# A change to a kernel

A Trainium2 kernel in Tile for eight cores. Each change is traced through the code before it is run; then its result is given, and at the end why.

## The inputs

From the reference program:

~~~python
kernel_name = 'mk_macaron_d1_jaxref_r8_3621d6'
_drawn_inputs = setup_float32
def setup_float32(seed: int=0):
    np.random.seed(seed)
    _w = jnp.asarray
    def _L0_attn_setup():
        import jax, jax.numpy as jnp
        import numpy as np
        B, N, DE, H, DH = (2, 128, 128, 16, 64)
        DK = H * DH
        MIN_EXP = -30.0
        EPS = 0.0001
        key = jax.random.key(0)
        ks = jax.random.split(key, 8)
        def g(i, shape, sc=1.0):
            return jax.random.normal(ks[i], shape, jnp.float32) * sc
        freqs = 10000.0 ** (-np.arange(DH // 2, dtype=np.float64) / (DH // 2))
        omega = jnp.asarray(np.tile(freqs[None, :], (H, 1)), jnp.float32)
        return {'x': g(0, (B, N, DE)), 'Wq': g(1, (DE, 2 * DK), 1.0 / np.sqrt(DE)), 'Wk': g(2, (DE, 2 * DK), 1.0 / np.sqrt(DE)), 'Wv': g(3, (DE, 2 * DK), 1.0 / np.sqrt(DE)), 'Wo': g(4, (2 * DK, DE), 1.0 / np.sqrt(2 * DK)), 'omega': omega, 'mu_raw': g(5, (H,)) - 2.0, 'sigma_raw': g(6, (H,)), 'eta_raw': jnp.ones((H,), jnp.float32), 'gamma_raw': jnp.ones((H,), jnp.float32), 'tau': jnp.ones((H,), jnp.float32), 'nu_raw': jnp.ones((H,), jnp.float32) * 4.0}
    _L0_attn_in = _L0_attn_setup()
    def _L0_ffn_setup():
        import jax, jax.numpy as jnp
        import numpy as np
        B, S, D = (4, 256, 128)
        E, K = (8, 2)
        H = 176
        key = jax.random.key(0)
        kx, kr, k1, k2, k3 = jax.random.split(key, 5)
        s = 0.02
        return {'x': jax.random.normal(kx, (B, S, D), dtype=jnp.float32), 'w_router': jax.random.normal(kr, (E, D), dtype=jnp.float32) * s, 'w1': jax.random.normal(k1, (E, D, H), dtype=jnp.float32) * s, 'w2': jax.random.normal(k2, (E, H, D), dtype=jnp.float32) * s, 'w3': jax.random.normal(k3, (E, D, H), dtype=jnp.float32) * s}
    _L0_ffn_in = _L0_ffn_setup()
    _d = {'L0_attn_x': _L0_attn_in['x'], 'L0_attn_Wq': _L0_attn_in['Wq'], 'L0_attn_Wk': _L0_attn_in['Wk'], 'L0_attn_Wv': _L0_attn_in['Wv'], 'L0_attn_Wo': _L0_attn_in['Wo'], 'L0_attn_omega': _L0_attn_in['omega'], 'L0_attn_mu_raw': _L0_attn_in['mu_raw'], 'L0_attn_sigma_raw': _L0_attn_in['sigma_raw'], 'L0_attn_eta_raw': _L0_attn_in['eta_raw'], 'L0_attn_gamma_raw': _L0_attn_in['gamma_raw'], 'L0_attn_tau': _L0_attn_in['tau'], 'L0_attn_nu_raw': _L0_attn_in['nu_raw'], 'L0_ffn_w_router': _L0_ffn_in['w_router'], 'L0_ffn_w1': _L0_ffn_in['w1'], 'L0_ffn_w2': _L0_ffn_in['w2'], 'L0_ffn_w3': _L0_ffn_in['w3']}
    _x0 = _d['L0_attn_x']
    _d['L0_attn_x'] = jax.random.normal(jax.random.fold_in(jax.random.key(0), 1), (8, 512, 128), dtype=_x0.dtype)
    del _x0
    return _d
def setup_float32(seed=0):
    import zlib
    import numpy as np
    out = dict(_drawn_inputs(seed))
    spreads = {'L0_attn_eta_raw': (1.0, 0.6),
     'L0_attn_gamma_raw': (1.0, 0.6),
     'L0_attn_tau': (1.0, 0.2),
     'L0_attn_nu_raw': (4.0, 0.6)}
    factors = {'L0_ffn_w_router': 8.0, 'L0_ffn_w1': 8.0, 'L0_ffn_w2': 8.0, 'L0_ffn_w3': 8.0}
    for name, (base, spread) in spreads.items():
        noise = np.random.default_rng([zlib.crc32(name.encode()), seed]).standard_normal(out[name].shape)
        drawn = base * np.exp(spread * noise) if base else spread * noise
        out[name] = jnp.asarray(drawn.astype(out[name].dtype))
    for name, factor in factors.items():
        out[name] = (out[name] * factor).astype(out[name].dtype)
    return out
def setup_inputs():
    return {k: jnp.asarray(v).astype(jnp.bfloat16) for k, v in setup_float32(0).items()}
~~~

## The kernel

This version passes the check below. Lines that stand in the diff are not repeated here, as marked.

~~~python
import math
import concourse.bass as bass
import concourse.tile as tile
from concourse import mybir
A = mybir.ActivationFunctionType
O = mybir.AluOpType
F32, BF, F32R, I32 = mybir.dt.float32, mybir.dt.bfloat16, mybir.dt.float32r, mybir.dt.int32
GROUPS = [list(range(8))]
C8 = ("core_a", "core_b", "hbm")
NG = 4
MAGIC = 12582912.0
TWO_PI = 2.0 * math.pi
PI_HI = 6.28125
PI_LO = TWO_PI - PI_HI
def input_shard_spec():
    spec = {"L0_attn_x": (None, C8, None), "L0_attn_omega": (C8, None)}
    for n in ("mu_raw", "sigma_raw", "eta_raw", "gamma_raw", "tau", "nu_raw"):
        spec["L0_attn_" + n] = (C8,)
    return spec
def kernel(tc, ins, outs):
    nc = tc.nc
    V, S, P, T = nc.vector, nc.scalar, nc.gpsimd, nc.tensor
# ... lines 23 to 32 stand in the diff
        pm = es.enter_context(tc.tile_pool(name="pm", bufs=2, space=bass.MemoryType.PSUM))
        py = es.enter_context(tc.tile_pool(name="py", bufs=1, space=bass.MemoryType.PSUM))
        def mmt(shape, dtype=F32, name="mm"):
            return pm.tile(shape, dtype, name=name, tag="mm")
        xb = cst.tile([128, NG, 128], BF, name="xb")
        xflat = x[:, :, :].rearrange("(g b) f d -> (b f) g d", g=NG)
        for g in range(NG):
# ... lines 40 to 51 stand in the diff
        w1 = cst.tile([128, 8, 176], BF, name="w1")
# ... lines 53 to 59 stand in the diff
        wkk = cst.tile([128, 2, 128], BF, name="wkk")
        wv = cst.tile([128, 2, 128], BF, name="wv")
        wo = cst.tile([128, 2, 128], BF, name="wo")
        for t, n in ((wq, "Wq"), (wkk, "Wk"), (wv, "Wv")):
            nc.sync.dma_start(out=t[:], in_=ins["L0_attn_" + n][:, :].rearrange("d (c k) -> d c k", c=2)[:, :, bass.ds(pid * 128, 128)])
        nc.sync.dma_start(out=wo[:], in_=ins["L0_attn_Wo"][:, :].rearrange("(c k) d -> k c d", c=2)[bass.ds(pid * 128, 128), :, :])
        identf = cst.tile([128, 128], F32, name="identf")
        identb = cst.tile([128, 128], BF, name="identb")
        P.memset(identf[:], 0.0)
        P.affine_select(out=identf[:], in_=identf[:], pattern=[[-1, 128]], compare_op=O.not_equal, fill=1.0, base=0, channel_multiplier=1)
        V.tensor_copy(identb[:], identf[:])
        mask = cst.tile([128, 128], F32, name="mask")
        P.memset(mask[:], 0.0)
        P.affine_select(out=mask[:], in_=mask[:], pattern=[[-1, 128]], compare_op=O.is_ge, fill=-1e20, base=0, channel_multiplier=1)
        sel = cst.tile([128, 2, 2], BF, name="sel")
        V.memset(sel[:], 0.0)
# ... lines 76 to 91 stand in the diff
        S.activation(em[:], pf[:, 0, :], A.Exp, scale=-1.0)
        V.tensor_scalar(em[:], em[:], 1.0, None, O.add)
        mu = cst.tile([128, 2], F32, name="mu")
        V.reciprocal(mu[:], em[:])
        V.tensor_scalar(mu[:], mu[:], 1e-4, None, O.add)
        sp = cst.tile([128, 4, 2], F32, name="sp")
        ab = cst.tile([128, 4, 2], F32, name="ab")
        S.activation(ab[:], pf[:, 1:5, :], A.Abs)
        S.activation(ab[:], ab[:], A.Exp, scale=-1.0)
        S.activation(ab[:], ab[:], A.Ln, bias=1.0)
        V.scalar_tensor_tensor(out=sp[:], in0=pf[:, 1:5, :], scalar=0.0, in1=ab[:], op0=O.max, op1=O.add)
        rmu = cst.tile([128, 2], F32, name="rmu")
        V.reciprocal(rmu[:], mu[:])
        nA = cst.tile([128, 2], F32, name="nA")
        V.scalar_tensor_tensor(out=nA[:], in0=sp[:, 0, :], scalar=-0.5, in1=rmu[:], op0=O.mult, op1=O.mult)
        AB = cst.tile([128, 2], F32, name="AB")
        V.tensor_tensor(out=AB[:], in0=sp[:, 1, :], in1=sp[:, 2, :], op=O.add)
        V.tensor_tensor(out=AB[:], in0=AB[:], in1=nA[:], op=O.subtract)
        nlnu = cst.tile([128, 2], F32, name="nlnu")
        S.activation(nlnu[:], sp[:, 3, :], A.Ln)
        V.tensor_scalar(nlnu[:], nlnu[:], -1.0, None, O.mult)
        coef = cst.tile([128, 2], F32, name="coef")
        V.tensor_scalar(coef[:], sp[:, 3, :], 64.0, -0.5, O.add, O.mult)
        V.tensor_tensor(out=coef[:], in0=coef[:], in1=pf[:, 5, :], op=O.mult)
        cz = cst.tile([128, 2], F32, name="cz")
        V.tensor_scalar(cz[:], coef[:], 0.0, -1e-12, O.is_equal, O.mult)
        V.tensor_tensor(out=coef[:], in0=coef[:], in1=cz[:], op=O.add)
        rc = cst.tile([128, 2], F32, name="rc")
        V.reciprocal(rc[:], coef[:])
        rc32 = cst.tile([128, 2], F32, name="rc32")
        V.tensor_scalar(rc32[:], rc[:], -32.0, None, O.mult)
        nmu = cst.tile([128, 2], F32, name="nmu")
        V.tensor_scalar(nmu[:], mu[:], -1.0, None, O.mult)
# ... lines 125 to 134 stand in the diff
            e2 = wk1.tile([128, 512], F32, name="e2")
            S.activation(e2[:], cl[:, 0, :], A.Exp, scale=2.0)
            lv = wk1.tile([128, 512], F32, name="lv")
            S.activation(lv[:], e2[:], A.Ln, scale=nA[:, hs], bias=AB[:, hs])
# ... lines 139 to 254 stand in the diff
                for j, (w, scl) in enumerate(((wq, 1.0), (wkk, -2.0))):
# ... lines 256 to 262 stand in the diff
                    J = 2 * half + k
                    T.matmul(p1[:, 256 * k : 256 * k + 256], xt[:, 128 * J : 128 * J + 128], M[:])
# ... lines 265 to 270 stand in the diff
                    for c in range(2):
# ... lines 272 to 277 stand in the diff
                    P.tensor_tensor(
                        out=DG[:, h, j, :, :],
                        in0=identf[:].unsqueeze(1).to_broadcast([128, 4, 128]),
# ... lines 281 to 350 stand in the diff
~~~

## The check

Each version is built for the chip and then run in the instruction-level simulator with its race detector on. The run must end, and the outputs must be finite and agree with the reference within bounds. A version can fail by a data race, a semaphore race, a deadlock, NaN or inf, wrong values, a read of memory that it has not written, or a refusal by the build. The simulator fills memory that was never written with NaN and refuses most reads of bytes that still belong to an earlier tile. Tile gives a tile its slot at its first write; tiles of one tag take their slots in the order in which the code first writes them, while other ready work may be reordered; a deadlock over slots is found when the kernel is built.

## Change 1, to the kernel above

~~~diff
--- before.py
+++ after.py
@@ -23,10 +23,13 @@
     out = outs[0]
     x = ins["L0_attn_x"]
     from contextlib import ExitStack
+    ACT = mybir.EngineType.Activation
     with ExitStack() as es:
+        es.enter_context(tc.manual_schedule(engines={ACT, mybir.EngineType.PE}))
         cst = es.enter_context(tc.tile_pool(name="cst", bufs=1))
         wk = es.enter_context(tc.tile_pool(name="wk", bufs=2))
         wk1 = es.enter_context(tc.tile_pool(name="wk1", bufs=1))
+        fw = es.enter_context(tc.tile_pool(name="fw", bufs=1))
         wk3 = es.enter_context(tc.tile_pool(name="wk3", bufs=3))
         px = es.enter_context(tc.tile_pool(name="px", bufs=3, space=bass.MemoryType.PSUM))
         pt = es.enter_context(tc.tile_pool(name="pt", bufs=2, space=bass.MemoryType.PSUM))
@@ -40,12 +43,12 @@
             nc.sync.dma_start(out=xb[:, g, :], in_=x[2 * g : 2 * g + 2, :, :].rearrange("b f d -> (b f) d"))
         prm = cst.tile([128, 6, 2], BF, name="prm")
         for k, n in enumerate(("mu_raw", "sigma_raw", "eta_raw", "gamma_raw", "nu_raw", "tau")):
-            nc.scalar.dma_start(out=prm[:, k, :], in_=ins["L0_attn_" + n][:].unsqueeze(0).to_broadcast([128, 2]))
+            nc.sync.dma_start(out=prm[:, k, :], in_=ins["L0_attn_" + n][:].unsqueeze(0).to_broadcast([128, 2]))
         omb = cst.tile([128, 1], BF, name="omb")
         om_d = ins["L0_attn_omega"]
         for h in range(2):
             for s in range(2):
-                nc.scalar.dma_start(out=omb[64 * h + 32 * s : 64 * h + 32 * s + 32, 0:1], in_=om_d[h, :].unsqueeze(1))
+                nc.sync.dma_start(out=omb[64 * h + 32 * s : 64 * h + 32 * s + 32, 0:1], in_=om_d[h, :].unsqueeze(1))
         wrT_b = cst.tile([128, 8], BF, name="wrT_b")
         wr_b = cst.tile([8, 128], BF, name="wr_b")
         nc.sync.dma_start(out=wr_b[:], in_=ins["L0_ffn_w_router"][:, :])
@@ -53,7 +56,7 @@
         w3 = cst.tile([128, 8, 176], BF, name="w3")
         w2 = cst.tile([128, 11, 128], BF, name="w2")
         nc.sync.dma_start(out=w1[:], in_=ins["L0_ffn_w1"][:, :, :].rearrange("e d h -> d e h"))
-        nc.scalar.dma_start(out=w3[:], in_=ins["L0_ffn_w3"][:, :, :].rearrange("e d h -> d e h"))
+        nc.sync.dma_start(out=w3[:], in_=ins["L0_ffn_w3"][:, :, :].rearrange("e d h -> d e h"))
         nc.sync.dma_start(out=w2[:], in_=ins["L0_ffn_w2"][:, :, :].rearrange("e h d -> (e h) d").rearrange("(c p) d -> p c d", p=128))
         pid = nc.sync.partition_id()
         wq = cst.tile([128, 2, 128], BF, name="wq")
@@ -76,16 +79,140 @@
         for h in range(2):
             V.memset(sel[64 * h : 64 * h + 64, 0, h : h + 1], 1.0)
             V.memset(sel[64 * h : 64 * h + 64, 1, h : h + 1], 0.25)
-        io = cst.tile([128, 3, 512], I32, name="io")
+        io = wk.tile([128, 3, 512], I32, name="io", tag="DG")
         P.iota(io[:, 0, :], pattern=[[-1, 512]], base=384, channel_multiplier=1)
         P.iota(io[:, 1, :], pattern=[[1, 512]], base=0, channel_multiplier=-1)
         P.iota(io[:, 2, :], pattern=[[1, 512]], base=0, channel_multiplier=0)
-        dtf = cst.tile([128, 3, 512], F32, name="dtf")
-        S.activation(dtf[:], io[:], A.Abs)
+        dtf = wk.tile([128, 3, 512], F32, name="dtf", tag="DG")
         ps = mmt([128, 8], BF)
         T.transpose(ps[:], wr_b[:], identb[0:8, 0:8])
         wrT = cst.tile([128, 8], F32, name="wrT")
         V.tensor_copy(wrT[:], ps[:])
+        eps = cst.tile([128, 1], F32, name="eps")
+        V.memset(eps[:], 1e-5)
+        mhalf = cst.tile([128, 1], F32, name="mhalf")
+        V.memset(mhalf[:], -0.5)
+        ebase = cst.tile([128, 8], F32, name="ebase")
+        V.memset(ebase[:], math.e)
+        def layernorm(src, dst):
+            st = wk.tile([128, 6], F32, name="ln_st")
+            mv = wk.tile([128, 2], F32, name="ln_mv")
+            V.bn_stats(out=st[:], in_=src)
+            V.bn_aggr(out=mv[:], in_=st[:])
+            rs = wk.tile([128, 1], F32, name="ln_rs")
+            V.tensor_scalar(rs[:], mv[:, 1:2], 1e-5, None, O.add)
+            P.tensor_tensor(out=rs[:], in0=rs[:], in1=mhalf[:], op=O.pow)
+            V.tensor_scalar(dst, src, mv[:, 0:1], rs[:], O.subtract, O.mult)
+        def ffn_route(src, xdt, pool_exp, tag):
+            xn = wk.tile([128, 128], F32, name="f_xn")
+            layernorm(src, xn[:])
+            pT = mmt([128, 128])
+            T.transpose(pT[:], xn[:], identf[:])
+            xTf = wk.tile([128, 128], F32, name="f_xTf")
+            xTb = fw.tile([128, 128], xdt, name="f_xTb" + tag)
+            V.tensor_copy(xTf[:], pT[:])
+            V.tensor_copy(xTb[:], pT[:])
+            pl = mmt([128, 8])
+            T.matmul(pl[:], xTf[:], wrT[:])
+            lg = wk.tile([128, 8], F32, name="f_lg")
+            V.tensor_copy(lg[:], pl[:])
+            top = wk.tile([128, 8], F32, name="f_top")
+            V.max(top[:], lg[:])
+            ex = wk.tile([128, 8], F32, name="f_ex")
+            sm = wk.tile([128, 1], F32, name="f_sm")
+            if pool_exp:
+                df = wk.tile([128, 8], F32, name="f_df")
+                V.tensor_scalar(df[:], lg[:], top[:, 0:1], None, O.subtract)
+                P.tensor_tensor(out=ex[:], in0=ebase[:], in1=df[:], op=O.pow)
+                V.reduce_sum(out=sm[:], in_=ex[:], axis=mybir.AxisListType.X)
+            else:
+                nm = wk.tile([128, 1], F32, name="f_nm")
+                V.tensor_scalar(nm[:], top[:, 0:1], -1.0, None, O.mult)
+                S.activation(ex[:], lg[:], A.Exp, bias=nm[:], accum_out=sm[:])
+            V.reciprocal(sm[:], sm[:])
+            gt = fw.tile([128, 8], F32, name="f_gt" + tag)
+            V.scalar_tensor_tensor(out=gt[:], in0=lg[:], scalar=top[:, 1:2], in1=ex[:], op0=O.is_ge, op1=O.mult)
+            V.tensor_scalar(gt[:], gt[:], sm[:], 0.5, O.mult, O.mult)
+            return xTb, gt
+        def ffn_experts(src, xTb, gt, wa, wb, dst):
+            hg = wk.tile([128, 1408], BF, name="f_hg")
+            for c in range(4):
+                pg = mmt([128, 352])
+                T.matmul(pg[:], xTb[:], wa[:, 2 * c : 2 * c + 2, :].rearrange("p e h -> p (e h)"))
+                sg = wk.tile([128, 352], F32, name="f_sg")
+                S.activation(sg[:], pg[:], A.Silu)
+                pu = mmt([128, 352])
+                T.matmul(pu[:], xTb[:], wb[:, 2 * c : 2 * c + 2, :].rearrange("p e h -> p (e h)"))
+                for e in range(2):
+                    V.scalar_tensor_tensor(
+                        out=hg[:, 352 * c + 176 * e : 352 * c + 176 * e + 176],
+                        in0=pu[:, 176 * e : 176 * e + 176],
+                        scalar=gt[:, 2 * c + e : 2 * c + e + 1],
+                        in1=sg[:, 176 * e : 176 * e + 176],
+                        op0=O.mult,
+                        op1=O.mult,
+                    )
+            hT = wk.tile([128, 11, 128], BF, name="f_hT")
+            for lo, hi in ((0, 8), (8, 11)):
+                ph = mmt([128, 128 * (hi - lo)], BF)
+                for c in range(lo, hi):
+                    T.transpose(ph[:, 128 * (c - lo) : 128 * (c - lo) + 128], hg[:, 128 * c : 128 * c + 128], identb[:])
+                V.tensor_copy(hT[:, lo:hi, :].rearrange("p c t -> p (c t)"), ph[:])
+            po = mmt([128, 128])
+            for c in range(11):
+                T.matmul(po[:], hT[:, c, :], w2[:, c, :], start=(c == 0), stop=(c == 10))
+            V.tensor_tensor(out=dst, in0=po[:], in1=src, op=O.add)
+        def exchange(dst, src, **pat):
+            with tc.collective(replica_groups=GROUPS, shared_outs=[dst], sems=1) as cc:
+                inc = cc.remote_dma_broadcast_einops(dst, src, remote_sem=cc.sems[0], **pat)
+                cc.wait_inc(cc.sems[0], inc, acquire=[dst])
+        w1r = cst.tile([128, 8, 176], F32R, name="w1r")
+        w3r = cst.tile([128, 8, 176], F32R, name="w3r")
+        S.copy(w1r[:], w1[:])
+        S.copy(w3r[:], w3[:])
+        x1 = cst.tile([128, NG, 128], F32, name="x1")
+        xT = [cst.tile([128, 2, 8, 64], BF, name=f"xT{g}") for g in range(NG)]
+        S.preload_act_table_set("natural_log_exp_and_others")
+        routed = [ffn_route(xb[:, g, :], F32R, False, str(g)) for g in range(NG)]
+        S.preload_act_table_set("silu_and_others")
+        for g in range(NG):
+            ffn_experts(xb[:, g, :], *routed[g], w1r, w3r, x1[:, g, :])
+            xn = wk.tile([128, 128], BF, name="a_xn")
+            layernorm(x1[:, g, :], xn[:])
+            pT = mmt([128, 128], BF)
+            T.transpose(pT[:], xn[:], identb[:])
+            mine = wk.tile([128, 2, 64], BF, name="a_mine")
+            V.tensor_copy(mine[:].rearrange("p b f -> p (b f)"), pT[:])
+            exchange(xT[g][:], mine[:], repeat="R p b f -> S p b R f")
+        S.activation(dtf[:], io[:], A.Abs)
+        M = cst.tile([128, 256], BF, name="M")
+        psv = mmt([128, 256], BF)
+        for c in range(2):
+            T.transpose(psv[:, 128 * c : 128 * c + 128], wv[:, c, :], identb[:])
+        wvT = cst.tile([128, 2, 128], BF, name="wvT")
+        V.tensor_copy(wvT[:].rearrange("p c d -> p (c d)"), psv[:])
+        psM = [mmt([128, 128]) for _ in range(2)]
+        for h in range(2):
+            r = slice(64 * h, 64 * h + 64)
+            for c in range(2):
+                T.matmul(psM[h][:], wvT[r, c, :], wo[r, c, :], start=(c == 0), stop=(c == 1))
+            V.tensor_copy(M[:, 128 * h : 128 * h + 128], psM[h][:])
+        om = cst.tile([128, 1], F32, name="om")
+        V.tensor_copy(om[:], omb[:])
+        for h in range(2):
+            V.tensor_scalar(om[64 * h + 32 : 64 * h + 64, :], om[64 * h + 32 : 64 * h + 64, :], -1.0, None, O.mult)
+        CS = cst.tile([128, 2, 512], BF, name="CS")
+        ang = wk1.tile([128, 2, 512], F32, name="ang", tag="M1")
+        rn = wk1.tile([128, 2, 512], F32, name="rn", tag="M2")
+        V.tensor_scalar(ang[:, 1, :], dtf[:, 2, :], om[:], None, O.mult)
+        V.tensor_scalar(ang[:, 0, :], dtf[:, 2, :], om[:], math.pi / 2, O.mult, O.add)
+        V.tensor_scalar(rn[:], ang[:], 1.0 / TWO_PI, MAGIC, O.mult, O.add)
+        V.tensor_scalar(rn[:], rn[:], -MAGIC, None, O.add)
+        V.scalar_tensor_tensor(out=ang[:], in0=rn[:], scalar=-PI_HI, in1=ang[:], op0=O.mult, op1=O.add)
+        V.scalar_tensor_tensor(out=ang[:], in0=rn[:], scalar=-PI_LO, in1=ang[:], op0=O.mult, op1=O.add)
+        V.tensor_scalar(ang[:], ang[:], 3.1415925, -3.1415925, O.min, O.max)
+        S.activation(CS[:], ang[:], A.Sin)
+        S.preload_act_table_set("natural_log_exp_and_others")
         pf = cst.tile([128, 6, 2], F32, name="pf")
         V.tensor_copy(pf[:], prm[:])
         em = cst.tile([128, 2], F32, name="em")
@@ -125,10 +252,11 @@
         EK = cst.tile([128, 2, 512], F32R, name="EK")
         EI = cst.tile([128, 2, 512], F32R, name="EI")
         RT = cst.tile([128, 2, 512], F32, name="RT")
+        RA = cst.tile([128, 2, 512], F32, name="RA")
         TT = cst.tile([128, 2, 512], F32, name="TT")
         for h in range(2):
             hs = slice(h, h + 1)
-            cl = wk1.tile([128, 2, 512], F32, name="cl")
+            cl = wk1.tile([128, 2, 512], F32, name="cl", tag="SQ")
             V.tensor_scalar(cl[:], dtf[:, 0:2, :], nmu[:, hs], -30.0, O.mult, O.max)
             S.activation(EK[:, h, :], cl[:, 1, :], A.Exp)
             S.activation(EI[:, h, :], cl[:, 0, :], A.Exp, scale=-1.0)
@@ -139,116 +267,12 @@
             V.tensor_tensor(out=e2[:], in0=cl[:, 0, :], in1=lv[:], op=O.subtract)
             S.activation(RT[:, h, :], e2[:], A.Exp, bias=nlnu[:, hs])
             V.tensor_scalar(TT[:, h, :], lv[:], rc32[:, hs], None, O.mult)
+            V.tensor_copy(RA[:, h, 0:128], RT[:, h, 384:512])
+            V.tensor_copy(RA[:, h, 128:512], RT[:, h, 128:512])
             V.scalar_tensor_tensor(out=TT[:, h, 384:512], in0=mask[:], scalar=rc[:, hs], in1=TT[:, h, 384:512], op0=O.mult, op1=O.add)
-        om = cst.tile([128, 1], F32, name="om")
-        V.tensor_copy(om[:], omb[:])
-        for h in range(2):
-            V.tensor_scalar(om[64 * h + 32 : 64 * h + 64, :], om[64 * h + 32 : 64 * h + 64, :], -1.0, None, O.mult)
-        CS = cst.tile([128, 2, 512], BF, name="CS")
-        ang = cst.tile([128, 2, 512], F32, name="ang")
-        rn = cst.tile([128, 2, 512], F32, name="rn")
-        V.tensor_scalar(ang[:, 1, :], dtf[:, 2, :], om[:], None, O.mult)
-        V.tensor_scalar(ang[:, 0, :], dtf[:, 2, :], om[:], math.pi / 2, O.mult, O.add)
-        V.tensor_scalar(rn[:], ang[:], 1.0 / TWO_PI, MAGIC, O.mult, O.add)
-        V.tensor_scalar(rn[:], rn[:], -MAGIC, None, O.add)
-        V.scalar_tensor_tensor(out=ang[:], in0=rn[:], scalar=-PI_HI, in1=ang[:], op0=O.mult, op1=O.add)
-        V.scalar_tensor_tensor(out=ang[:], in0=rn[:], scalar=-PI_LO, in1=ang[:], op0=O.mult, op1=O.add)
-        V.tensor_scalar(ang[:], ang[:], 3.1415925, -3.1415925, O.min, O.max)
-        S.activation(CS[:], ang[:], A.Sin)
-        M = cst.tile([128, 256], BF, name="M")
-        psv = mmt([128, 256], BF)
-        for c in range(2):
-            T.transpose(psv[:, 128 * c : 128 * c + 128], wv[:, c, :], identb[:])
-        wvT = cst.tile([128, 2, 128], BF, name="wvT")
-        V.tensor_copy(wvT[:].rearrange("p c d -> p (c d)"), psv[:])
-        psM = [mmt([128, 128]) for _ in range(2)]
-        for h in range(2):
-            r = slice(64 * h, 64 * h + 64)
-            for c in range(2):
-                T.matmul(psM[h][:], wvT[r, c, :], wo[r, c, :], start=(c == 0), stop=(c == 1))
-            V.tensor_copy(M[:, 128 * h : 128 * h + 128], psM[h][:])
-        eps = cst.tile([128, 1], F32, name="eps")
-        V.memset(eps[:], 1e-5)
-        mhalf = cst.tile([128, 1], F32, name="mhalf")
-        V.memset(mhalf[:], -0.5)
-        def layernorm(src, dst):
-            st = wk.tile([128, 6], F32, name="ln_st")
-            mv = wk.tile([128, 2], F32, name="ln_mv")
-            V.bn_stats(out=st[:], in_=src)
-            V.bn_aggr(out=mv[:], in_=st[:])
-            rs = wk.tile([128, 1], F32, name="ln_rs")
-            V.tensor_scalar(rs[:], mv[:, 1:2], 1e-5, None, O.add)
-            P.tensor_tensor(out=rs[:], in0=rs[:], in1=mhalf[:], op=O.pow)
-            V.tensor_scalar(dst, src, mv[:, 0:1], rs[:], O.subtract, O.mult)
-        def ffn(src, dst):
-            xn = wk.tile([128, 128], F32, name="f_xn")
-            layernorm(src, xn[:])
-            pT = mmt([128, 128])
-            T.transpose(pT[:], xn[:], identf[:])
-            xTf = wk.tile([128, 128], F32, name="f_xTf")
-            xTb = wk.tile([128, 128], BF, name="f_xTb")
-            S.copy(xTf[:], pT[:])
-            V.tensor_copy(xTb[:], pT[:])
-            pl = mmt([128, 8])
-            T.matmul(pl[:], xTf[:], wrT[:])
-            lg = wk.tile([128, 8], F32, name="f_lg")
-            V.tensor_copy(lg[:], pl[:])
-            top = wk.tile([128, 8], F32, name="f_top")
-            V.max(top[:], lg[:])
-            nm = wk.tile([128, 1], F32, name="f_nm")
-            V.tensor_scalar(nm[:], top[:, 0:1], -1.0, None, O.mult)
-            ex = wk.tile([128, 8], F32, name="f_ex")
-            sm = wk.tile([128, 1], F32, name="f_sm")
-            S.activation(ex[:], lg[:], A.Exp, bias=nm[:], accum_out=sm[:])
-            V.reciprocal(sm[:], sm[:])
-            gt = wk.tile([128, 8], F32, name="f_gt")
-            V.scalar_tensor_tensor(out=gt[:], in0=lg[:], scalar=top[:, 1:2], in1=ex[:], op0=O.is_ge, op1=O.mult)
-            V.tensor_scalar(gt[:], gt[:], sm[:], 0.5, O.mult, O.mult)
-            hg = wk.tile([128, 1408], BF, name="f_hg")
-            for c in range(4):
-                pg = mmt([128, 352])
-                T.matmul(pg[:], xTb[:], w1[:, 2 * c : 2 * c + 2, :].rearrange("p e h -> p (e h)"))
-                sg = wk.tile([128, 352], BF, name="f_sg")
-                S.activation(sg[:], pg[:], A.Silu)
-                pu = mmt([128, 352])
-                T.matmul(pu[:], xTb[:], w3[:, 2 * c : 2 * c + 2, :].rearrange("p e h -> p (e h)"))
-                for e in range(2):
-                    V.scalar_tensor_tensor(
-                        out=hg[:, 352 * c + 176 * e : 352 * c + 176 * e + 176],
-                        in0=pu[:, 176 * e : 176 * e + 176],
-                        scalar=gt[:, 2 * c + e : 2 * c + e + 1],
-                        in1=sg[:, 176 * e : 176 * e + 176],
-                        op0=O.mult,
-                        op1=O.mult,
-                    )
-            hT = wk.tile([128, 11, 128], BF, name="f_hT")
-            for lo, hi in ((0, 8), (8, 11)):
-                ph = mmt([128, 128 * (hi - lo)], BF)
-                for c in range(lo, hi):
-                    T.transpose(ph[:, 128 * (c - lo) : 128 * (c - lo) + 128], hg[:, 128 * c : 128 * c + 128], identb[:])
-                V.tensor_copy(hT[:, lo:hi, :].rearrange("p c t -> p (c t)"), ph[:])
-            po = mmt([128, 128])
-            for c in range(11):
-                T.matmul(po[:], hT[:, c, :], w2[:, c, :], start=(c == 0), stop=(c == 10))
-            V.tensor_tensor(out=dst, in0=po[:], in1=src, op=O.add)
-        def exchange(dst, src, **pat):
-            with tc.collective(replica_groups=GROUPS, shared_outs=[dst], sems=1) as cc:
-                inc = cc.remote_dma_broadcast_einops(dst, src, remote_sem=cc.sems[0], **pat)
-                cc.wait_inc(cc.sems[0], inc, acquire=[dst])
-        x1 = cst.tile([128, NG, 128], F32, name="x1")
-        xT = [cst.tile([128, 2, 8, 64], BF, name=f"xT{g}") for g in range(NG)]
-        for g in range(NG):
-            xf = wk.tile([128, 128], F32, name="xf")
-            V.tensor_copy(xf[:], xb[:, g, :])
-            ffn(xf[:], x1[:, g, :])
-            xn = wk.tile([128, 128], BF, name="a_xn")
-            layernorm(x1[:, g, :], xn[:])
-            pT = mmt([128, 128], BF)
-            T.transpose(pT[:], xn[:], identb[:])
-            mine = wk.tile([128, 2, 64], BF, name="a_mine")
-            V.tensor_copy(mine[:].rearrange("p b f -> p (b f)"), pT[:])
-            exchange(xT[g][:], mine[:], repeat="R p b f -> S p b R f")
-        def attention(b, ysrc):
+        prepped = {}
+        OFF = [0, 1024, 128, 512]
+        def prep_a(b):
             xt = xT[b // 2][:, b % 2, :, :].rearrange("p r f -> p (r f)")
             QK = wk.tile([128, 2, 2, 512], BF, name="QK")
             for c in range(2):
@@ -256,7 +280,7 @@
                     p1 = mmt([128, 512])
                     T.matmul(p1[:], w[:, c, :], xt)
                     S.activation(QK[:, c, j, :], p1[:], A.Copy, scale=scl)
-            Vp = wk.tile([128, 4, 256], BF, name="Vp")
+            Vp = wk3.tile([128, 4, 256], BF, name="Vp")
             for half in range(2):
                 p1 = mmt([128, 512])
                 for k in range(2):
@@ -265,6 +289,9 @@
                 S.copy(Vp[:, 2 * half : 2 * half + 2, :].rearrange("p j m -> p (j m)"), p1[:])
             SQ = wk1.tile([128, 2, 2, 512], BF, name="SQ")
             P.tensor_tensor(out=SQ[:], in0=QK[:], in1=QK[:], op=O.mult)
+            prepped[b] = [QK, Vp, SQ]
+        def prep_b(b):
+            QK, Vp, SQ = prepped[b]
             pn = mmt([128, 2, 4, 2])
             for j in range(2):
                 for I in range(4):
@@ -272,6 +299,14 @@
                         T.matmul(pn[:, j, I, :], SQ[:, c, j, 128 * I : 128 * I + 128], sel[:, j, :], start=(c == 0), stop=(c == 1))
             nrm = wk.tile([128, 2, 4, 2], F32, name="nrm")
             V.tensor_copy(nrm[:], pn[:])
+            M1 = wk1.tile([128, 2, 2, 512], BF, name="M1")
+            M2 = wk1.tile([128, 2, 2, 512], BF, name="M2")
+            RO = wk.tile([128, 2, 2, 512], BF, name="RO")
+            f4 = "p c j t -> p (c j) t"
+            V.tensor_tensor(out=M1[:].rearrange(f4), in0=QK[:].rearrange(f4), in1=CS[:, 0, :].unsqueeze(1).to_broadcast([128, 4, 512]), op=O.mult)
+            V.tensor_tensor(out=M2[:].rearrange(f4), in0=QK[:].rearrange(f4), in1=CS[:, 1, :].unsqueeze(1).to_broadcast([128, 4, 512]), op=O.mult)
+            V.tensor_tensor(out=RO[:, 0], in0=M1[:, 0], in1=M2[:, 1], op=O.subtract)
+            V.tensor_tensor(out=RO[:, 1], in0=M1[:, 1], in1=M2[:, 0], op=O.add)
             DG = wk.tile([128, 2, 2, 4, 128], F32R, name="DG")
             for h in range(2):
                 for j in range(2):
@@ -281,70 +316,116 @@
                         in1=nrm[:, j, :, h].unsqueeze(2).to_broadcast([128, 4, 128]),
                         op=O.mult,
                     )
-            M1 = wk1.tile([128, 2, 2, 512], BF, name="M1")
-            M2 = wk1.tile([128, 2, 2, 512], BF, name="M2")
-            RO = wk.tile([128, 2, 2, 512], BF, name="RO")
-            f4 = "p c j t -> p (c j) t"
-            V.tensor_tensor(out=M1[:].rearrange(f4), in0=QK[:].rearrange(f4), in1=CS[:, 0, :].unsqueeze(1).to_broadcast([128, 4, 512]), op=O.mult)
-            V.tensor_tensor(out=M2[:].rearrange(f4), in0=QK[:].rearrange(f4), in1=CS[:, 1, :].unsqueeze(1).to_broadcast([128, 4, 512]), op=O.mult)
-            V.tensor_tensor(out=RO[:, 0], in0=M1[:, 0], in1=M2[:, 1], op=O.subtract)
-            V.tensor_tensor(out=RO[:, 1], in0=M1[:, 1], in1=M2[:, 0], op=O.add)
-            yp = py.tile([128, 512], F32, name="yp")
-            for h in range(2):
-                hp = slice(64 * h, 64 * h + 64)
-                off = [0, 128, 384, 768]
-                L = wk.tile([128, 1280], F32, name="L")
-                banks = [px.tile([128, 512], F32, name="xp", tag="xp") for _ in range(3)]
-                place = [(0, 0), (0, 128), (1, 0), (2, 0)]
-                for I in range(4):
+            prepped[b] = (RO, Vp, DG)
+        st = {}
+        ysrc = [cst.tile([128, 2, 8, 64], BF, name=f"ysrc{g}") for g in range(NG)]
+        yrcv = [cst.tile([128, 8, 2, 64], BF, name=f"yrcv{g}") for g in range(NG)]
+        def scores(u):
+            b, h = divmod(u, 2)
+            RO, Vp, DG = prepped[b]
+            hp = slice(64 * h, 64 * h + 64)
+            L = wk.tile([128, 1280], F32, name="L")
+            for rows, o0 in (((0, 2), 0), ((3,), 512), ((1,), 1024)):
+                bk = px.tile([128, 512], F32, name="xp", tag="xp")
+                w = 0
+                for I in rows:
                     n = 128 * (I + 1)
-                    bk, o = place[I]
-                    X = banks[bk][:, o : o + n]
+                    X = bk[:, w : w + n]
+                    w += n
                     T.matmul(X, DG[:, h, 0, I, :], EI[:, h, 512 - n : 512], start=True, stop=False, skip_group_check=True)
                     for c in range(2):
                         T.matmul(X, RO[hp, c, 0, 128 * I : 128 * I + 128], RO[hp, c, 1, 0:n], start=False, stop=False, skip_group_check=True)
                     for J in range(I + 1):
                         d = I - J
                         T.matmul(X[:, 128 * J : 128 * J + 128], EK[:, h, 128 * d : 128 * d + 128], DG[:, h, 1, J, :], start=False, stop=(J == I), skip_group_check=True)
-                    V.scalar_tensor_tensor(out=L[:, off[I] : off[I] + n], in0=X, scalar=0.0, in1=RT[:, h, 512 - n : 512], op0=O.max, op1=O.mult)
-                S.activation(L[:], L[:], A.Ln, bias=1.0)
-                mx = wk.tile([128, 4], F32, name="mx")
-                G = wk.tile([128, 1280], F32, name="G")
-                for I in range(4):
-                    n = 128 * (I + 1)
-                    V.tensor_tensor_reduce(out=G[:, off[I] : off[I] + n], in0=L[:, off[I] : off[I] + n], in1=TT[:, h, 512 - n : 512], scale=coef[:, h : h + 1], scalar=-3.0e38, op0=O.add, op1=O.max, accum_out=mx[:, I : I + 1])
-                V.tensor_scalar(mx[:], mx[:], -1.0, None, O.mult)
-                Pb = wk.tile([128, 1280], BF, name="Pb")
-                sm = wk.tile([128, 4], F32, name="sm")
-                for I in range(4):
-                    n = 128 * (I + 1)
-                    S.activation(Pb[:, off[I] : off[I] + n], G[:, off[I] : off[I] + n], A.Exp, bias=mx[:, I : I + 1], accum_out=sm[:, I : I + 1])
-                V.reciprocal(sm[:], sm[:])
-                DR = wk.tile([128, 4, 128], BF, name="DR")
-                P.tensor_tensor(out=DR[:], in0=identf[:].unsqueeze(1).to_broadcast([128, 4, 128]), in1=sm[:].unsqueeze(2).to_broadcast([128, 4, 128]), op=O.mult)
-                for J in range(4):
-                    n = 512 - 128 * J
-                    pp = pt.tile([128, 512], F32, name="pp", tag="pp")
+                tab = RA[:, h, :] if len(rows) == 2 else RT[:, h, 512 - w : 512]
+                V.scalar_tensor_tensor(out=L[:, o0 : o0 + w], in0=bk[:, 0:w], scalar=0.0, in1=tab, op0=O.max, op1=O.mult)
+            st[u] = L
+        def logs(u):
+            S.activation(st[u][:], st[u][:], A.Ln, bias=1.0)
+        def soft(u):
+            b, h = divmod(u, 2)
+            L = st[u]
+            mx = wk.tile([128, 4], F32, name="mx")
+            G = wk.tile([128, 1280], F32, name="G")
+            for I in (3, 2, 1, 0):
+                n = 128 * (I + 1)
+                sl = slice(OFF[I], OFF[I] + n)
+                V.tensor_tensor_reduce(out=G[:, sl], in0=L[:, sl], in1=TT[:, h, 512 - n : 512], scale=coef[:, h : h + 1], scalar=-3.0e38, op0=O.add, op1=O.max, accum_out=mx[:, I : I + 1])
+            V.tensor_scalar(mx[:], mx[:], -1.0, None, O.mult)
+            Pb = wk.tile([128, 1280], BF, name="Pb")
+            sm = wk.tile([128, 4], F32, name="sm")
+            for I in (3, 2, 1, 0):
+                n = 128 * (I + 1)
+                sl = slice(OFF[I], OFF[I] + n)
+                S.activation(Pb[:, sl], G[:, sl], A.Exp, bias=mx[:, I : I + 1], accum_out=sm[:, I : I + 1])
+            V.reciprocal(sm[:], sm[:])
+            DR = wk.tile([128, 4, 128], BF, name="DR")
+            P.tensor_tensor(out=DR[:], in0=identf[:].unsqueeze(1).to_broadcast([128, 4, 128]), in1=sm[:].unsqueeze(2).to_broadcast([128, 4, 128]), op=O.mult)
+            st[u] = (Pb, DR)
+        yps = {}
+        def values(u):
+            b, h = divmod(u, 2)
+            Vp = prepped[b][1]
+            Pb, DR = st.pop(u)
+            if h == 0:
+                yps[b] = py.tile([128, 512], F32, name="yp")
+            yp = yps[b]
+            PTs = {}
+            for Js in ((0,), (1, 3), (2,)):
+                pp = pt.tile([128, 512], F32, name="pp", tag="pp")
+                PT = wk3.tile([128, 512], BF, name="PT")
+                w = 0
+                for J in Js:
+                    PTs[J] = PT[:, w : w + 512 - 128 * J]
                     for I in range(J, 4):
-                        T.matmul(pp[:, 128 * (I - J) : 128 * (I - J) + 128], Pb[:, off[I] + 128 * J : off[I] + 128 * J + 128], DR[:, I, :])
-                    PT = wk3.tile([128, 512], BF, name="PT")
-                    S.copy(PT[:, 0:n], pp[:, 0:n])
-                    T.matmul(yp[:, 128 * J : 512], Vp[:, J, 128 * h : 128 * h + 128], PT[:, 0:n], start=(h == 0 and J == 0), stop=(h == 1 and J == 3), skip_group_check=True)
-            V.tensor_copy(ysrc, yp[:])
-        for g in range(NG):
-            ysrc = cst.tile([128, 2, 8, 64], BF, name=f"ysrc{g}")
-            yrcv = cst.tile([128, 8, 2, 64], BF, name=f"yrcv{g}")
-            for bb in range(2):
-                attention(2 * g + bb, ysrc[:, bb, :, :].rearrange("p r f -> p (r f)"))
-            exchange(yrcv[:], ysrc[:], rearrange="R p b S f -> S p R b f")
+                        T.matmul(pp[:, w : w + 128], Pb[:, OFF[I] + 128 * J : OFF[I] + 128 * J + 128], DR[:, I, :])
+                        w += 128
+                S.copy(PT[:, 0:w], pp[:, 0:w])
+                for J in Js:
+                    T.matmul(yp[:, 128 * J : 512], Vp[:, J, 128 * h : 128 * h + 128], PTs[J], start=(h == 0 and J == 0), stop=(h == 1 and J == 2), skip_group_check=True)
+            if h == 1:
+                g, bb = divmod(b, 2)
+                V.tensor_copy(ysrc[g][:, bb, :, :].rearrange("p r f -> p (r f)"), yp[:])
+                if bb == 1:
+                    exchange(yrcv[g][:], ysrc[g][:], rearrange="R p b S f -> S p R b f")
+        x2 = cst.tile([128, NG, 128], F32, name="x2")
+        routed2 = {}
+        def second_route(g):
             pr = mmt([128, 128])
             for r in range(8):
-                T.matmul(pr[:], yrcv[:, r].rearrange("p b f -> p (b f)"), identb[:], start=(r == 0), stop=(r == 7))
-            x2 = wk.tile([128, 128], F32, name="x2")
-            V.tensor_tensor(out=x2[:], in0=pr[:], in1=x1[:, g, :], op=O.add)
+                T.matmul(pr[:], yrcv[g][:, r].rearrange("p b f -> p (b f)"), identb[:], start=(r == 0), stop=(r == 7))
+            V.tensor_tensor(out=x2[:, g, :], in0=pr[:], in1=x1[:, g, :], op=O.add)
+            routed2[g] = ffn_route(x2[:, g, :], BF, True, str(g))
+        def second_experts(g):
             ob = wk.tile([128, 128], BF, name="ob")
-            ffn(x2[:], ob[:])
+            ffn_experts(x2[:, g, :], *routed2[g], w1, w3, ob[:])
             og = cst.tile([128, 8, 128], BF, name=f"og{g}")
             exchange(og[:], ob[:], repeat="R p f -> S p R f")
             for bb in range(2):
                 nc.sync.dma_start(out=out[2 * g + bb, :, :].rearrange("(r f) d -> f r d", f=64), in_=og[64 * bb : 64 * bb + 64, :, :])
+        NU = 16
+        prep_a(0)
+        prep_b(0)
+        for u in range(NU + 2):
+            if u < NU:
+                scores(u)
+            if u >= 2:
+                values(u - 2)
+            if u < NU:
+                logs(u)
+            if 1 <= u <= NU:
+                soft(u - 1)
+            nb = u // 2 + 1
+            if nb < 8:
+                if u % 2 == 0:
+                    prep_a(nb)
+                else:
+                    prep_b(nb)
+            if u >= 6 and u % 4 == 3 and u < NU + 1:
+                second_route((u - 7) // 4)
+        S.preload_act_table_set("silu_and_others")
+        for g in range(3):
+            second_experts(g)
+        second_route(3)
+        second_experts(3)
~~~

### Trace

1. Hunks in diff order.
 - Setup: `tc.manual_schedule` for ACT and PE; new pool `fw`, bufs=1.
 - Loads: `prm`, `omb` and `w3` move from the scalar queue to sync.
 - `io` and `dtf` move to `wk` tag "DG". The helpers move up; `ffn` splits into `ffn_route` and `ffn_experts`. New tiles include `ebase`, `w1r`, `w3r` and `df`. `ang`/`rn` take `wk1` tags M1/M2.
 - Tables: new `RA`; `cl` takes tag SQ.
 - Attention: split into `prep_a`, `prep_b`, `scores`, `logs`, `soft`, `values`. `Vp` goes to `wk3`, score banks are repacked, and a 16-unit pipeline with second routes ends the kernel.

2. With ACT and PE held to program order, the question is whether any slot is wanted before the code has emitted its last reader. The pipeline's lifetimes by iteration u:
 - `QK(b)` is written by prep_a at u=2b-2 and last read by prep_b at 2b-1. `QK(b+2)` comes at 2b+2. Two slots suffice.
 - `SQ(b)`, one slot: read by the `pn` matmuls at 2b-1; `SQ(b+1)` is written at 2b.
 - `RO(b)` and `DG(b)`: written at 2b-1, read by scores at 2b and 2b+1. The b+2 tiles come at 2b+3.
 - `Vp(b)`, three slots: its last read is values(2b+1) at u=2b+3; `Vp(b+3)` is written at 2b+4. This is tight but correct; two slots would not do.
 - `L(u)`: read by soft(u) at u+1; `L(u+2)` comes at u+2.
 - `Pb(u)`, `DR(u)`: written at u+1, read at u+2; the next user of the slot is written at u+3.
 - `yp`, one slot: values(2b) opens it, values(2b+1) copies it out, and values(2b+2) follows.
 Every reuse follows the last reader in code order, so the fixed order contains no cycle.

3. Trips. At u=0, scores(0) uses `prepped[0]`, made before the loop; logs(0) and prep_a(1) follow. At u=1: scores(1), logs(1), soft(0), prep_b(1). At u=2, scores(2) has b=1, ready, and values(0) pops the `(Pb, DR)` that soft(0) stored. In the middle, u=7 runs values(5), soft(6), prep_b(4), then second_route(0). At u=13 prep_b(7) runs, before scores(14). At u=16 values(14) and soft(15) run; u=17 runs values(15) only. `logs(u)` runs at u and soft(u) at u+1, so no soft reads a raw `L`.

4. Does second_route read `yrcv` before its exchange? The exchange for g is emitted after unit 4g+3, at iteration 4g+5. Routes 0, 1, 2 are at 7, 11, 15, against exchanges at 5, 9, 13. Route 3 follows the loop, whose last iteration emits exchange 3. `cc.wait_inc(..., acquire=[dst])` precedes each read. Closed.

5. Score packing. Rows (0,2): I=0 fills columns 0-127, I=2 fills 128-511. I=2's `start=True` clears the bank's written bits, but not its data, as the Trainium skill's PSUM page says; I=0's group has already issued all its matmuls, and matmuls complete in order. Row 3 fills 512 columns and row 1 fills 256. The evacuation reads exactly `bk[:, 0:w]`. `L` gets I=0 at 0, I=2 at 128, I=3 at 512 and I=1 at 1024: `OFF = [0, 1024, 128, 512]` agrees, and 1280 columns are all written before `Ln`.

6. `RA` must match: I=0 wants RT columns 384-511, I=2 wants 128-511. The two copies put exactly these at 0-127 and 128-511. Rows 3 and 1 take `RT[:, h, 0:512]` and `RT[:, h, 256:512]`. The `RT` activation precedes the copies.

7. Value packing. J=0 has width 512; J=1 and J=3 have 384+128=512; J=2 has 256. `PTs[J]` is sliced before w advances, so J=3 is at 384-511. The `pp` matmuls are single writes, so repeated starts destroy no sum. In `yp`, the only start is h=0, J=0 over all 512 columns. The new order 0,1,3,2 ends at J=2, where stop now stands.

8. Shared tags. "DG" gives `io` and `dtf` one slot each. DG(0) waits for `io`, last read by the Abs; DG(1) waits for `dtf`, last read by `cl` at h=1. Both reads are emitted before prep_b(0). The DG tile is 8192 bytes against 6144. `ang`, `rn` and `cl` are 4096 bytes, the same as M1, M2 and SQ in BF16; their final reads (Sin, the range reduction, the table loop) also precede prep. `fw` reuses "f_xTb0" for F32R then BF16: the first expert pass ended before the loop.

9. PSUM: pm 2 + px 3 + pt 2 + py 1 = 8 banks. `psM` needs both mm slots: `psv` is copied to `wvT` before them, and nothing else takes an mm slot until each is copied into `M`. `pg`/`pu` alternate and are read inside each c.

10. SBUF bytes, approximate. cst: about 85,500, including five 4096 tables and sixteen 2048 exchange tiles. wk: about 39,500 twice. wk1 16,384; wk3 3×3072=9,216; fw about 2,200. This gives about 192,500 against about 212,800 usable, some 20 KB clear.

11. Numerics and operands. First route: `xTb` and `w1r`/`w3r` are all F32R, written by `V.tensor_copy` and `S.copy`; both matmul operands match, and 352 F32 columns fit a bank. The second uses BF16 `w1`, `w3` with BF16 `xTb`. `ebase` holds e, and `df` is at most 0, so `pow` on GpSimd gives finite exponentials; its operands are all SBUF, and `sm` then comes from reduce_sum. Without pool_exp, `accum_out` writes `sm`. `bn_stats` now takes BF16 `xb`; VectorE computes in FP32 with converted input, so the `xf` copy is unnecessary.

12. Activation tables. Does a preload leave a wrong set active? Sin follows the "silu_and_others" preload. The skill states that the back end puts a load before every activation that needs one, so the preload affects time. Whether the builder accepts these set names cannot be read here; "natural_log_exp_and_others" is named by the skill, the other is not.

13. Collectives: twelve exchanges as before, each with its own context and its own destination in `cst` (`xT`, `yrcv`, `og` per g). No destination slot is recycled, so no remote write can meet an earlier tile. All cores emit the same sequence.

14. Weighing. No fault was found. The riskiest new access is prep_a(b+3)'s write of `Vp` against values(2b+1), closed by `wk3`'s three slots and the emission at 2b+4 after 2b+3. What remains is builder acceptance of the manual schedule and the preloads. The forecast is a pass.

Verdict before the run: it passes the check (chance of passing: 83 in 100).

### Result

The version passed the check.

## Why change 1 passed

A near version deadlocked:

~~~text
concourse.bass_interp.DeadlockException: Deadlock detected!
Tile Vp_1018 (needed by I-1022, InstTensorCopy from kernel.py::289) is waiting for a slot of tag 'Vp' (without tag= or offset=, a tile's tag is its name) of pool 'wk' (bufs=2); all of that tag's slots are held by Vp_762, Vp_847.
If the tiles on a line above must be live at the same time, raise bufs= for their tag or give some of them another tag.
Core 0, ins I-1026, InstTensorCopy from kernel.py::289 deadlocked waiting for instruction I-1022, InstTensorCopy from kernel.py::289 to start in instruction I-1026
[cut]
~~~

From that version to this one:

~~~diff
--- before.py
+++ after.py
@@ -281,5 +281,5 @@
                     T.matmul(p1[:], w[:, c, :], xt)
                     S.activation(QK[:, c, j, :], p1[:], A.Copy, scale=scl)
-            Vp = wk.tile([128, 4, 256], BF, name="Vp")
+            Vp = wk3.tile([128, 4, 256], BF, name="Vp")
             for half in range(2):
                 p1 = mmt([128, 512])
~~~

The place that decides between the two versions is the lifetime of `Vp`. `prep_a(2)` runs at u=2 and writes the third `Vp`. At that point `Vp(0)` is still wanted: `values(0)` has been emitted, but `values(1)`, its last reader, comes at u=3. `Vp(1)` is not read before u=4. Three tiles are therefore live, and `Vp = wk3.tile([128, 4, 256], BF, name="Vp")` supplies three slots. `Vp(3)` comes at u=4, after `values(1)`, so the count never reaches four.

The near version differs only in drawing the tile from `wk`, with `bufs=2`. Its message agrees: `Vp_1018`, needed by I-1022, waits while `Vp_762` and `Vp_847` hold every slot. That these are b=2, 0 and 1 is likely, by creation order.

The code closes the cycle. `tc.manual_schedule` covers ACT, so `S.copy(Vp[...])` in `prep_a(2)` stands ahead of the `S.copy(PT[...])` of `values(1)`, which feeds the matmul that would free `Vp(0)`. I-1026, likely the second half's copy, waits behind I-1022.

The rule, slots for every tile live at once in a fixed order, follows from the code and the message. In the earlier kernel two slots sufficed because `attention` emitted all readers of a `Vp` before the next one.

On a chip. No chip run of this version is shown, and a pass in the simulator leaves that open.

The trace in hindsight. Step 2 decided it: it put the last read of `Vp(b)` at u=2b+3 and the write of `Vp(b+3)` at 2b+4, and said that two slots would not do, which is what the near version showed. The loop trips, bank packing, column offsets and byte sums recount as given. One claim in step 9 is false: `psM` does not need both mm slots, because `psM[0]` is copied into `M` before `psM[1]` is first written, and a tile takes its slot only at its first write. The bank count there still stands. The result settles the doubt in step 12 about the builder accepting "silu_and_others" and the one in step 14 about the manual schedule. Step 12 rested on no printed line for that name.

To carry over. When a kernel is turned into a software pipeline with an engine held to program order, count for each tag how many tiles are written up to and including the instruction that uses the oldest one last, and check that its pool gives the tag at least that many slots.
